# A change to a kernel

A Trainium2 kernel in raw Bass. Each change is traced through the code before it is run; then its result is given, and at the end why.

## The inputs

From the reference program:

~~~python
kernel_name = 'mk_gnn_preln_d4_gnn_r32_f04e7c'
~~~

The reference program's inputs, by name, type and shape:

~~~text
x: float32 [3125, 256]
src: int32 [50000]
dst: int32 [50000]
edge_attr_64: float32 [50000, 64]
edge_type_8: int32 [50000]
edge_weight: float32 [50000]
L0_gnn_weight: float32 [8, 256, 256]
L0_gnn_h_bias: float32 [256]
L0_gnn_loop_weight: float32 [256, 256]
L1_gnn_W1_self: float32 [256, 512]
L1_gnn_W1_neigh: float32 [256, 512]
L1_gnn_b1: float32 [512]
L1_gnn_W2_pool: float32 [512, 512]
L1_gnn_b2_pool: float32 [512]
L1_gnn_W2_self: float32 [512, 512]
L1_gnn_W2_neigh: float32 [512, 512]
L1_gnn_b2: float32 [512]
L1_gnn_W3_neigh: float32 [512, 512]
L1_gnn_b3: float32 [512]
L1_gnn_W4_self: float32 [512, 512]
L1_gnn_W4_neigh: float32 [512, 512]
L1_gnn_b4: float32 [512]
L1_gnn_W_fc: float32 [512, 256]
L1_gnn_b_fc: float32 [256]
L2_gnn_weight: float32 [256, 256]
L3_gnn_weight: float32 [320, 256]
L3_gnn_bias: float32 [256]
~~~

## The kernel

This version passes the check below. Parts that the changes do not touch are left out, as marked.

~~~python
from contextlib import ExitStack
import numpy as np
import concourse.bass as bass
from concourse import mybir
F32 = mybir.dt.float32
BF16 = mybir.dt.bfloat16
I32 = mybir.dt.int32
ALU = mybir.AluOpType
ACT = mybir.ActivationFunctionType
P = 128
UN = 5
def build_gnn(nc, x_in, src_in, dst_in, attr_in, type_in, weight_in,
              w0_in, b0_in, loop_in,
              w1s_in, w1n_in, b1_in, wp_in, bp_in, w2s_in, w2n_in, b2_in, w3_in, b3_in,
              w4s_in, w4n_in, b4_in, wfc_in, bfc_in, wl2_in, wl3_in, bl3_in, out):
    N, D = x_in.shape
    (E,) = src_in.shape
    R = w0_in.shape[0]
    HID = w1s_in.shape[1]
    DE = attr_in.shape[1]
    T = 5 * (-(-N // (P * 5)))
    NP = T * P
    TI = T // UN
    CAP = 41
    SPW = 32
    GB = 8
    ROUNDS = 2 * GB * (-(-(E // P + T) // (2 * GB)))
    RI = ROUNDS // (2 * GB)
    RC = ROUNDS + CAP
    EP = max(p for p in range(1, P + 1) if E % p == 0)
    EC = E // EP
    HC = 40
    HS = EC // HC
    assert EC % HC == 0 and HS % 2 == 0
    ZROW = NP
    REC = 3 * SPW + 3
    SPILLS = T + -(-E // SPW)
    KD, KH = D // P, HID // P
    EPS = 1e-5
    HALF = float(np.float32(0.5) ** np.float32(0.5))
    SLOTS2 = [u % 2 for u in range(UN)]
    USES = [3, 2]
    with ExitStack() as ctx:
        def sb(name, shape, dt=F32):
            return ctx.enter_context(nc.sbuf_tensor(name, shape, dt))
        def sem(name):
            return ctx.enter_context(nc.semaphore(name))
        def sems(prefix, names):
            return {n: sem(f"{prefix}_{n}") for n in names.split()}
        def dram(name, shape, dt=F32):
            return nc.dram_tensor(name, shape, dt)
# ... lines 52 to 65 left out
        acc = sb("acc", [P, T * HID])
        H = sb("H", [P, T, HID])
        G = sb("G", [P, GB, HID])
        attr_sum = sb("attr_sum", [P, T, DE])
        idx = sb("idx", [P, 2, RC], I32)
        wt = sb("wt", [P, RC])
        round_tile = sb("round_tile", [1, RC], I32)
        wreg = sb("wreg", [P, 3 * KH * HID])
        tile_in = sb("tile_in", [P, 2, HID])
        tile_T = sb("tile_T", [P, 2, HID])
        stats = sb("stats", [P, T, 6])
        mv = sb("mv", [P, T, 2])
        std = sb("std", [P, T])
        rstd = sb("rstd", [P, T])
        nmr = sb("nmr", [P, T])
        recs = sb("recs", [P, T, 3], I32)
        node_of = sb("node_of", [P, T], I32)
        degf = sb("degf", [P, T])
        startf = sb("startf", [P, T])
        outdeg = sb("outdeg", [P, T])
        win_at = sb("win_at", [P, T], I32)
        attr_at = sb("attr_at", [P, T], I32)
        attr_lo = sb("attr_lo", [P, T])
        attr_hi = sb("attr_hi", [P, T])
        attr_atf = sb("attr_atf", [P, T])
        pool_at2 = sb("pool_at2", [P, 1], I32)
        ones_row = sb("ones_row", [1, P])
        rdeg = sb("rdeg", [P, T])
        rdeg1 = sb("rdeg1", [P, T])
        norm_in = sb("norm_in", [P, T])
        norm_out = sb("norm_out", [P, T])
# ... lines 97 to 102 left out
        ident = sb("ident", [P, P])
# ... lines 104 to 122 left out
        ps_T = [ctx.enter_context(nc.psum_tensor(f"ps_T{i}", [P, HID], F32)) for i in range(2)]
        ps_o = [ctx.enter_context(nc.psum_tensor(f"ps_o{i}", [P, HID], F32)) for i in range(5)]
        ps_m = ctx.enter_context(nc.psum_tensor("ps_m", [P, HID], F32))
        acc512 = acc[:, :].rearrange("p (t f) -> p t f", t=T)
        acc256 = acc[:, 0:T * D].rearrange("p (t f) -> p t f", t=T)
        POOL_AT = [*range(3 * UN, 5 * UN), *range(2 * UN), 13, 14, 10, 11, 12]
# ... lines 129 to 135 left out
        wl2 = wreg[:, 0:KD * D].rearrange("p (k n) -> p k n", k=KD)
# ... lines 137 to 139 left out
        UPPER = T * D
# ... lines 141 to 164 left out
        def fold_buf(i):
            a = KH * D + i * KH * HID
            return Hflat[:, a:a + KH * HID].rearrange("p (k n) -> p k n", k=KH)
        f_left, f_leftT, f_F, f_M, f_S = [fold_buf(i) for i in range(5)]
        f_row = Hflat[0:1, KH * D + 5 * KH * HID:KH * D + 5 * KH * HID + 2 * HID].rearrange("p (a n) -> p a n", a=2)
        f_bias = tile_in[:, :, :].rearrange("p s f -> p (s f)").rearrange("p (a k n) -> p a k n", a=2, k=KH)
        f_bcol = stats[:, 0:4, 0:4]
        ld = sems("ld", "edges x zero_x w0 loopw zero tail rec keys nodes x2 l2 l3")
        pr = sems("pr", "const hot hist sums carry key turned pos placed nodes norm x flat out_counts out_stored out_in norm_in")
        win_in = [sem(f"win_in{i}") for i in range(TI)]
        spb = sems("spb", "run dve window stored")
        ea = sems("ea", "at in step sum dve load window")
        fo = sems("fo", "turned lhs done out left right bias bcol")
        made = "in turned lhs mm"
        L = {"t0": sems("t0", f"{made} out kept sent0 sent1"), "tm": sems("tm", "out kept"),
             "thp": sems("thp", f"{made} out kept"), "tv": sems("tv", f"{made} out"),
             "tg": sems("tg", "out"),
             "t2": sems("t2", f"{made} out"), "t3": sems("t3", "out"), "ro": sems("ro", f"{made} kept out")}
        SENDERS = "tm thp tv tg t2 t3 ro".split()
        sent = [sem(f"sent{u}") for u in range(UN)]
        gather_in = [[sem(f"gather_in{h}_{u}") for u in range(GB)] for h in range(2)]
        rows_in = [sem(f"rows_in{h}") for h in range(2)]
        acc_done = sem("acc_done")
        SPL = [sems(f"spl{n}", "dve load row") for n in range(7)]
        dve_chain = sem("dve_chain")
        act_chain = sem("act_chain")
        ln_var = sem("ln_var")
        ln_std = sem("ln_std")
        ln_ready = sem("ln_ready")
        whole = sem("whole")
        PER_PASS = GB + ROUNDS
        MARKS = 24
        mark = sb("mark", [1, MARKS])
        HOT0 = 3
        SPB_AT, SPB_PER = 2, 13
        EA_AT, EA_PER = 2, 9
        FOLD = [(w4s_in, [(f_wfc, f_F, 0, D)]),
# ... lines 202 to 207 left out
        FOLD_BIAS = {1: ((2, 3), [biasA]), 4: ((0, 1), [biasC, biasB])}
        FOLDED = sum(v.shape[0] // P * len(outs) for v, outs in FOLD) + 3
        class Chain:
            def __init__(self, eng, s):
                self.eng, self.sem, self.base, self.n = eng, s, 0, 0
            def __call__(self, ins):
                ins.then_inc(self.sem, 1)
                self.n += 1
            def sync(self):
                self.eng.wait_ge(self.sem, self.base + self.n)
            def link(self, ins):
                self(ins)
                self.sync()
        def w(eng, s, v):
            if not isinstance(v, int) or v > 0:
                eng.wait_ge(s, v)
        def apart(eng):
            eng.nop(nofuse=True)
        def loop(eng, n, body, chain=None, first=0, head=1, tail=0):
            start = chain.n if chain else 0
            for i in range(first, first + head):
                body(i)
            done = chain.n if chain else 0
            per = (done - start) // head if chain else 0
            at = first + head
            if n - tail > at:
                with eng.Fori(at, n - tail) as i:
                    if chain:
                        chain.base, chain.n = (i - at) * per + done, 0
                    body(i)
                    if chain:
                        assert chain.n == per
                if chain:
                    chain.base, chain.n = 0, done + (n - tail - at) * per
            for i in range(n - tail, n):
                body(i)
        def is_last(i, u):
            return isinstance(i, int) and i == TI - 1 and u == UN - 1
        def previous(i, u):
            return (i, u - 1) if u else (i - 1, UN - 1)
        def following(i, u):
            return (i, u + 1) if u + 1 < UN else (i + 1, 0)
        def with_next(now, ahead=None, before=None):
            def body(i):
                for u in range(UN):
                    more = not is_last(i, u)
                    j, v = following(i, u)
                    if before and more:
                        before(j, v)
                    if ahead and more and v:
                        ahead(j, v)
                    now(i, u)
                    if ahead and more and not v:
                        ahead(j, v)
            return body
        def slot_sent(eng, ph, i, u):
            if not (isinstance(i, int) and i == 0):
                eng.wait_ge(sent[u], 16 * (SENDERS.index(ph) * TI + i))
        def lag(u):
            return 1 if u == 0 else 2
        def gathered(wide, h, u):
            return G[:, u, 0:HID] if wide == HID else G[:, u, h * D:(h + 1) * D]
        def slot_uses(i, u):
            if isinstance(i, int) and i == 0:
                return u
            return (i - 1) * USES[u % 2] + u // 2 + (UN if u % 2 == 0 else 0)
        block = ctx.enter_context(nc.Block())
        @block.sync
        def _(sp):
# ... lines 277 to 280 left out
            FT = N // P
# ... lines 282 to 307 left out
            def row_numbers(n):
                kind = 1 if n == 0 else 0
                def body(i):
                    for h in range(2):
                        for u in range(GB):
                            w(sp, gather_in[h][u], (n * RI + i) * 16)
                        sp.dma_start(slot_idx[:, h, :], idx[:, kind, bass.ds(i * 2 * GB + h * GB, GB)])\
                            .then_inc(rows_in[h], 16)
                loop(sp, RI, body)
# ... lines 317 to 330 left out
        def _(po):
# ... lines 332 to 379 left out
            def scatter(ph, table, width, rows=None, **bound):
                for t in range(T):
                    po.wait_ge(L[ph]["out"], t + 1)
                    po.indirect_dma_start(out=table, out_offset=bass.IndirectOffsetOnAxis(ap=node_of[:, t:t + 1], axis=0),
                                          in_=rows(t) if rows else G[:, t % UN, 0:width], in_offset=None, **bound).then_inc(sent[t % UN], 16)
                for u in range(UN):
                    po.wait_ge(sent[u], 16 * TI * (SENDERS.index(ph) + 1))
            def gathers(n, table, width):
# ... lines 388 to 391 left out
                            po.tensor_copy(pool_at2[:, :], attr_at[:, bass.ds(i - 1, 1)]).then_inc(ea["at"], 1)
# ... lines 393 to 409 left out
                S = SPL[n]
# ... lines 411 to 421 left out
            def spill_attributes():
                with po.If(q_total):
                    with po.Fori(0, q_total) as q:
                        po.wait_ge(ea["dve"], q * EA_PER + 1)
                        po.dma_start(sp_rec[:, :], spill[bass.ds(q, 1), :, :].rearrange("q p c -> p (q c)"))\
                            .then_inc(ea["load"], 16)
                        po.wait_ge(ea["dve"], q * EA_PER + 1 + EA_AT)
                        apart(po)
                        po.indirect_dma_start(out=sp_attr, out_offset=None, in_=attr_row,
                                              in_offset=bass.IndirectOffsetOnAxis(ap=sp_at[:, :], axis=1))\
                            .then_inc(ea["window"], 16)
# ... lines 433 to 448 left out
        def _(act):
            ch = Chain(act, act_chain)
            def roots(n):
                act.wait_ge(ln_var, n + 1)
                act.activation(std[:, :], std[:, :], ACT.Sqrt).then_inc(ln_std, 1)
            def tile_turned(i, u, per=1):
                T_, s = i * UN + u, u % 2
                w(act, S["mm"], (T_ + 1 - lag(u)) * per)
                act.wait_ge(S["turned"], T_ + 1)
                act.activation(tile_T[:, s, :], ps_T[s][:, :], ACT.Copy).then_inc(S["lhs"], 1)
            def folded_in(n, tile):
                last = act.value_load(ends[0:1, bass.ds(tile, 1)], min_val=1, max_val=ROUNDS)
                act.wait_ge(acc_done, n * PER_PASS + GB + last)
                apart(act)
            def spilled(n):
                with act.If(act_q_total):
                    act.wait_ge(whole, n + 1)
            roots(0)
            S = L["t0"]
            act.wait_ge(ln_ready, 1)
            def go_in(i, u, tile=None, ago=None):
                T_ = i * UN + u if tile is None else tile
                w(act, S["turned"], T_ + 1 - (ago or lag(u)))
                apart(act)
                act.activation(tile_in[:, u % 2, 0:D], x[:, T_, :], ACT.Relu, bias=nmr[:, bass.ds(T_, 1)],
                               scale=rstd[:, bass.ds(T_, 1)]).then_inc(S["in"], 1)
            def turned0(i, u, tile=None, ago=None):
                T_ = i * UN + u if tile is None else tile
                w(act, S["mm"], (T_ + 1 - (ago or lag(u))) * 5)
                act.wait_ge(S["turned"], T_ + 1)
                act.activation(tile_T[:, u % 2, 0:D], ps_T[u % 2][:, 0:D], ACT.Copy).then_inc(S["lhs"], 1)
            def rows_out(i, u, tile=None):
                T_ = i * UN + u if tile is None else tile
# ... lines 482 to 492 left out
            def first_tiles(t):
                go_in(0, 0, t, 1)
                turned0(0, 0, t, 1)
                rows_out(0, 0, t)
# ... lines 497 to 510 left out
            for n, (v, outs) in enumerate(FOLD):
                rows = v.shape[0]
                if n:
                    act.wait_ge(fo["turned"], turned)
                act.dma_start(f_left[:, 0:rows // P, :], v.rearrange("(m p) k -> p m k", p=P)).then_inc(fo["left"], 16)
                for k in range(KH):
                    act.wait_ge(fo["turned"], turned + 1)
                    if n and k == 0:
                        act.wait_ge(fo["done"], done)
                    act.activation(f_leftT[:, k, 0:rows], ps_T[k % 2][:, 0:rows], ACT.Copy).then_inc(fo["lhs"], 1)
                    turned += 1
                for (_, dest, lo, width) in outs:
                    for m in range(rows // P):
                        done += 1
                        act.wait_ge(fo["done"], done)
                        act.activation(dest[:, m, lo:lo + width], ps_o[m][:, 0:width], ACT.Copy).then_inc(fo["out"], 1)
                if n in FOLD_BIAS:
                    pair, dests = FOLD_BIAS[n]
                    if n == 4:
                        act.wait_ge(fo["turned"], turned)
                    act.wait_ge(fo["bias"], 16 * 6)
                    for a, b in enumerate(pair):
                        for k in range(KH):
# ... lines 534 to 537 left out
                    for dest in dests:
                        done += 1
                        act.wait_ge(fo["done"], done)
                        act.activation(dest[:, :], ps_m[:, :], ACT.Copy).then_inc(fo["out"], 1)
            act_q_total = act.value_load(small_i[0:1, 3, 0:1], min_val=0, max_val=SPILLS)
            roots(1)
            S = L["tm"]
            act.wait_ge(ln_ready, 2)
            def rows_h(i):
                for u in range(UN):
                    T_ = i * UN + u
                    slot_sent(act, "tm", i, u)
                    apart(act)
                    act.activation(G[:, u, 0:D], x[:, T_, :], ACT.Relu, bias=nmr[:, bass.ds(T_, 1)],
                                   scale=rstd[:, bass.ds(T_, 1)]).then_inc(S["out"], 1)
                    act.activation(H[:, T_, 0:D], x[:, T_, :], ACT.Relu, bias=nmr[:, bass.ds(T_, 1)],
                                   scale=rstd[:, bass.ds(T_, 1)]).then_inc(S["kept"], 1)
            loop(act, TI, rows_h)
            act.wait_ge(S["kept"], T)
            S = L["thp"]
            spilled(1)
            def pool_in(i, u):
                T_, s = i * UN + u, u % 2
                folded_in(1, T_)
                w(act, S["turned"], T_ + 1 - lag(u))
                apart(act)
                act.activation(tile_in[:, s, 0:D], H[:, T_, 0:D], ACT.Copy).then_inc(S["in"], 1)
                act.activation(tile_in[:, s, D:2 * D], acc256[:, T_, :], ACT.Identity, scale=rdeg[:, bass.ds(T_, 1)])\
                    .then_inc(S["in"], 1)
            def pool_turned(i, u):
                tile_turned(i, u, 2)
            def pool_out(i, u):
                T_, bank = i * UN + u, 2 * (u % 2)
                act.wait_ge(S["mm"], 2 * T_ + 1)
                at = POOL_AT[T_] if isinstance(i, int) else T_ - 2 * UN
                apart(act)
                act.activation(acc512[:, at, :], ps_o[bank][:, :], ACT.Relu).then_inc(S["out"], 1)
                act.wait_ge(S["mm"], 2 * T_ + 2)
                apart(act)
                act.activation(H[:, T_, :], ps_o[bank + 1][:, :], ACT.Copy).then_inc(S["kept"], 1)
            pool_in(0, 0)
            pool_turned(0, 0)
            loop(act, TI, with_next(pool_out, pool_turned, pool_in), head=2, tail=1)
            act.wait_ge(S["kept"], T)
            S = L["tv"]
            spilled(2)
            def max_tile(i, u):
                T_, s = i * UN + u, u % 2
                folded_in(2, T_)
                w(act, S["turned"], T_ + 1 - lag(u))
                apart(act)
                act.activation(tile_in[:, s, :], acc512[:, T_, :], ACT.Copy).then_inc(S["in"], 1)
                tile_turned(i, u)
                act.wait_ge(S["mm"], T_ + 1)
                apart(act)
                act.activation(H[:, T_, :], ps_o[u][:, :], ACT.Copy).then_inc(S["out"], 1)
            loop(act, TI, with_next(max_tile))
            roots(2)
            S = L["t2"]
            act.wait_ge(ln_ready, 3)
            def in2(i, u):
                T_ = i * UN + u
                w(act, S["turned"], T_ + 1 - lag(u))
                apart(act)
                act.activation(tile_in[:, u % 2, 0:D], x[:, T_, :], ACT.Relu, bias=nmr[:, bass.ds(T_, 1)],
                               scale=rstd[:, bass.ds(T_, 1)]).then_inc(S["in"], 1)
            def out2(i, u):
                if isinstance(i, int) and i == 0 and u == 0:
                    return
                i, u = previous(i, u)
                slot_sent(act, "t2", i, u)
                act.wait_ge(S["mm"], i * UN + u + 1)
                act.activation(G[:, u, 0:D], ps_o[u][:, 0:D], ACT.Copy).then_inc(S["out"], 1)
            in2(0, 0)
            loop(act, TI, with_next(out2, before=in2), tail=1)
            out2(TI, 0)
            act.wait_ge(pr["norm"], 1)
            act.activation(normtmp[:, :, :], normtmp[:, :, :], ACT.Sqrt).then_inc(pr["norm"], 1)
            roots(3)
            S = L["t3"]
            act.wait_ge(ln_ready, 4)
            def rows3(i):
                for u in range(UN):
                    T_ = i * UN + u
                    slot_sent(act, "t3", i, u)
                    apart(act)
                    act.activation(G[:, u, 0:D], x[:, T_, :], ACT.Relu, bias=nmr[:, bass.ds(T_, 1)],
                                   scale=rstd[:, bass.ds(T_, 1)]).then_inc(S["out"], 1)
            loop(act, TI, rows3)
            S = L["ro"]
            act.wait_ge(pr["norm_in"], 1)
            spilled(6)
            def last_tile(i, u):
                T_, s = i * UN + u, u % 2
                folded_in(6, T_)
                w(act, S["turned"], T_ + 1 - lag(u))
                apart(act)
                act.activation(tile_in[:, s, 0:D], acc256[:, T_, :], ACT.Identity, scale=norm_in[:, bass.ds(T_, 1)])\
                    .then_inc(S["in"], 1)
                act.activation(tile_in[:, s, D:D + DE], attr_sum[:, T_, :], ACT.Identity, scale=norm_in[:, bass.ds(T_, 1)])\
                    .then_inc(S["in"], 1)
                w(act, S["mm"], T_ + 1 - lag(u))
                act.wait_ge(S["turned"], T_ + 1)
                act.activation(tile_T[:, s, 0:D], ps_T[s][:, 0:D], ACT.Copy).then_inc(S["lhs"], 1)
                act.activation(tile_T[0:DE, s, D:D + P], ps_T[s][0:DE, D:D + P], ACT.Copy).then_inc(S["lhs"], 1)
                act.wait_ge(S["mm"], T_ + 1)
                apart(act)
                act.activation(acc256[:, T_, :], ps_o[u][:, 0:D], ACT.Relu).then_inc(S["kept"], 1)
            loop(act, TI, with_next(last_tile))
        @block.tensor
        def _(pe):
            pe.wait_ge(pr["const"], 8)
            def turn(S, T_, s, widths, n_in=1):
                pe.wait_ge(S["in"], (T_ + 1) * n_in)
                for k, width in enumerate(widths):
                    mm = pe.transpose(ps_T[s][0:width, k * P:(k + 1) * P], tile_in[:, s, k * P:k * P + width], ident[:, :])
                mm.then_inc(S["turned"], 1)
            def count(step, s, first):
                pe.wait_ge(pr["hot"], HOT0 + step * 2 + 2)
                for c in range(HC):
                    mm = pe.matmul(ps_m[0:T, 0:P], hi_hot[:, s, c, :], lo_hot[:, s, c, :],
                                   start=first and c == 0, stop=c == HC - 1, skip_group_check=True)
                mm.then_inc(pr["hist"], 1)
            S = L["t0"]
            def turn0(i, u, tile=None, ago=None):
                T_ = i * UN + u if tile is None else tile
                w(pe, S["lhs"], T_ + 1 - (ago or lag(u)))
                turn(S, T_, u % 2, [P] * KD)
            def multiply0(i, u, tile=None):
                T_ = i * UN + u if tile is None else tile
                s = u % 2
                pe.wait_ge(S["lhs"], T_ + 1)
                for c in range(4):
                    w(pe, S["out"], (T_ - 1) * 4 + c + 1)
# ... lines 672 to 676 left out
                for k in range(KD):
                    pe.matmul(ps_o[4][:, 0:D], tile_T[:, s, k * P:(k + 1) * P], loopw[:, k, :], start=k == 0, stop=False)
                pe.matmul(ps_o[4][:, 0:D], ident[:, :], x[:, T_, :], start=False, stop=True).then_inc(S["mm"], 1)
            def first_tiles(t):
                turn0(0, 0, t, 1)
                for s in range(2):
                    count(t * 2 + s, s, isinstance(t, int) and s == 0)
                if isinstance(t, int):
                    pe.wait_ge(ld["loopw"], 1)
                multiply0(0, 0, t)
            loop(pe, UN, first_tiles)
            pe.wait_ge(pr["sums"], 1)
            pe.matmul(ps_m[0:T, 0:2], upper, tot, start=True, stop=True).then_inc(pr["carry"], 1)
            pe.wait_ge(pr["key"], 1)
            for a, row in enumerate((0, 3, 4)):
                mm = pe.transpose(ps_m[:, P + a * 32:P + a * 32 + T], hist[:, row, :], ident[0:T, 0:T])
            mm.then_inc(pr["turned"], 1)
            turn0(1, 0)
            loop(pe, TI, with_next(multiply0, before=turn0), first=1, tail=1)
            pe.wait_ge(S["out"], 4 * T)
            pe.wait_ge(S["kept"], T)
            def count_src(i):
                count(HS + i, 0, isinstance(i, int))
# ... lines 700 to 703 left out
            for n, (v, outs) in enumerate(FOLD):
                rows = v.shape[0]
                pe.wait_ge(fo["left"], 16 * (n + 1))
                for k in range(KH):
                    if turned >= 2:
                        pe.wait_ge(fo["lhs"], turned - 1)
                    for m in range(rows // P):
                        mm = pe.transpose(ps_T[k % 2][:, m * P:(m + 1) * P], f_left[:, m, k * P:(k + 1) * P], ident[:, :])
# ... lines 712 to 725 left out
                if n in FOLD_BIAS:
                    bcol += 2 * KH
                    pe.wait_ge(fo["bcol"], bcol)
                    pe.wait_ge(fo["out"], out_n)
                    def add(a, right, width, first, last=False):
                        for k in range(KH):
                            mm = pe.matmul(ps_m[:, 0:width], f_bias[:, a, k, :], right[:, k, 0:width],
                                           start=first and k == 0, stop=last and k == KH - 1, skip_group_check=True)
                        return mm
                    def add_row(r, width):
                        return pe.matmul(ps_m[:, 0:width], ones_row[:, :], f_row[0:1, r, 0:width],
                                         start=False, stop=True, skip_group_check=True)
# ... lines 738 to 742 left out
                    else:
                        add(0, f_S, HID, True)
                        add(1, f_M, HID, False, True).then_inc(fo["done"], 1)
                        out_n += 1
                        pe.wait_ge(fo["out"], out_n)
# ... lines 748 to 751 left out
            def pool_and_y():
                S = L["thp"]
                def turn_next(i, u):
                    w(pe, S["lhs"], i * UN + u + 1 - lag(u))
                    turn(S, i * UN + u, u % 2, [P] * KH, 2)
                def multiply(i, u):
                    T_, s = i * UN + u, u % 2
                    pe.wait_ge(S["lhs"], T_ + 1)
                    for bank, weights, row, free in ((2 * s, w_hp, biasB, "out"), (2 * s + 1, w_y, biasC, "kept")):
                        w(pe, S[free], T_ + 1 - lag(u))
                        for k in range(KH):
                            pe.matmul(ps_o[bank][:, :], tile_T[:, s, k * P:(k + 1) * P], weights[:, k, :],
                                      start=k == 0, stop=False)
                        pe.matmul(ps_o[bank][:, :], ones_row[:, :], row[0:1, :], start=False, stop=True).then_inc(S["mm"], 1)
                turn_next(0, 0)
                loop(pe, TI, with_next(multiply, before=turn_next), tail=1)
                pe.wait_ge(S["out"], T)
                pe.wait_ge(S["kept"], T)
            def product(ph, widths, weights, wide, lhs_per=1, n_in=1, row=None, add=None, free="out", ahead=True):
                S = L[ph]
                def turn_next(i, u):
                    w(pe, S["lhs"], (i * UN + u + 1 - lag(u)) * lhs_per)
                    turn(S, i * UN + u, u % 2, widths, n_in)
                def multiply(i, u):
                    T_, s = i * UN + u, u % 2
                    pe.wait_ge(S["lhs"], (T_ + 1) * lhs_per)
                    w(pe, S[free], T_ + 1 - UN)
                    for k, width in enumerate(widths):
                        mm = pe.matmul(ps_o[u][:, 0:wide], tile_T[0:width, s, k * P:(k + 1) * P], weights[0:width, k, :],
                                       start=k == 0, stop=row is None and add is None and k == len(widths) - 1)
                    if row is not None:
                        mm = pe.matmul(ps_o[u][:, 0:wide], ones_row[:, :], row, start=False, stop=True)
                    if add is not None:
                        mm = pe.matmul(ps_o[u][:, 0:wide], ident[:, :], add[:, T_, :], start=False, stop=True)
                    mm.then_inc(S["mm"], 1)
                def own(i, u):
                    turn_next(i, u)
                    multiply(i, u)
                if ahead:
                    turn_next(0, 0)
                    loop(pe, TI, with_next(multiply, before=turn_next), tail=1)
                else:
                    loop(pe, TI, with_next(own))
                pe.wait_ge(S[free], T)
            pe.wait_ge(fo["out"], out_n)
            pool_and_y()
            product("tv", [P] * KH, w_v, HID, add=H, ahead=False)
            pe.wait_ge(ld["l2"], 16)
            product("t2", [P] * KD, wl2, D)
            pe.wait_ge(ld["l3"], 48)
            product("ro", [P] * KD + [DE], wl3, D, lhs_per=2, n_in=2, row=biasC[0:1, 0:D], free="kept", ahead=False)
        @block.vector
        def _(ve):
            ch = Chain(ve, dve_chain)
            marks = (mark[:, k:k + 1] for k in range(MARKS))
            bc = lambda a, n: a.unsqueeze(2).to_broadcast([a.shape[0], a.shape[1], n])
            ve.wait_ge(pr["const"], 8)
            ch(ve.tensor_copy(iota_f[:, :], iota_i[:, :]))
            ch(ve.tensor_copy(part_f[:, :], part_i[:, :]))
            ch(ve.tensor_copy(iota_b, iota_i[:, :]))
            ch(ve.memset(idx[:, 0, :], ZROW))
# ... lines 813 to 825 left out
            ve.scalar_tensor_tensor(out=e3i[:, :, 1], in0=edge_i[:, 1, :], scalar=float(R), in1=edge_i[:, 2, :],
                                    op0=ALU.mult, op1=ALU.add).then_inc(pr["hot"], 1)
            ve.tensor_copy(e3[:, :, 2], edge_i[:, 3, :].bitcast(F32)).then_inc(pr["hot"], 1)
            def layer_norm(n):
                def sums(i):
                    for u in range(UN):
                        ch(ve.bn_stats(stats[:, i * UN + u, :], x[:, i * UN + u, :]))
                loop(ve, TI, sums, ch)
                ch.sync()
                for t in range(T):
                    ch(ve.bn_aggr(mv[:, t, :], stats[:, t, :]))
                ch.sync()
                ve.tensor_scalar(std[:, :], mv[:, :, 1], EPS, None, ALU.add).then_inc(ln_var, 1)
                ve.wait_ge(ln_std, n + 1)
                ch.link(ve.reciprocal(rstd[:, :], std[:, :]))
                if n == 3:
                    ch.link(ve.tensor_tensor(rstd[:, :], rstd[:, :], norm_out[:, :], ALU.mult))
                ve.scalar_tensor_tensor(out=nmr[:, :], in0=mv[:, :, 0], scalar=-1.0, in1=rstd[:, :],
                                        op0=ALU.mult, op1=ALU.mult).then_inc(ln_ready, 1)
            ve.wait_ge(ld["x"], 32)
            layer_norm(0)
            ve.wait_ge(ld["w0"], 16 * (R + 2))
            ve.tensor_scalar(loopw, loopw, HALF, None, ALU.mult).then_inc(ld["loopw"], 1)
            def hot(a, step, s):
                at = bass.ds(step * HC, HC)
                ve.tensor_tensor(lo_hot[:, s, :, :], bc(edge_b[:, 2 * a, at], P),
                                 iota_b[0:EP, :].unsqueeze(1).to_broadcast([EP, HC, P]), ALU.is_equal)\
                    .then_inc(pr["hot"], 1)
                ve.tensor_tensor(hi_hot[:, s, :, :], bc(edge_b[:, 2 * a + 1, at], T),
                                 iota_b[0:EP, 0:T].unsqueeze(1).to_broadcast([EP, HC, T]), ALU.is_equal)\
                    .then_inc(pr["hot"], 1)
            def hot_dst(i):
                for s in range(2):
                    w(ve, pr["hist"], i * 2 + s - 1)
                    hot(0, i * 2 + s, s)
# ... lines 861 to 874 left out
            ve.tensor_copy(hist[:, 4, :], hist[:, 7, :]).then_inc(pr["key"], 1)
            ve.wait_ge(pr["turned"], 1)
            for a in range(3):
                ch(ve.tensor_copy(cols[:, a, :], ps_m[:, P + a * 32:P + a * 32 + T]))
# ... lines 879 to 982 left out
            def tile_turned(S, wide, last=None):
                def step(i, u):
                    T_, s = i * UN + u, u % 2
                    w(ve, S["mm"], T_ + 1 - lag(u))
                    ve.wait_ge(S["turned"], T_ + 1)
                    ve.tensor_copy(tile_T[:, s, 0:wide], ps_T[s][:, 0:wide]).then_inc(S["lhs"], 1)
                    if last:
                        ve.tensor_copy(tile_T[0:last, s, wide:wide + P], ps_T[s][0:last, wide:wide + P]).then_inc(S["lhs"], 1)
                return step
            def rounds(n, wide, kind, beside=None, head=1, turns=RI, between=None):
                view = acc256 if wide == D else acc512
                piece = T * wide // GB
                for k in range(GB):
                    ve.memset(acc[:, k * piece:(k + 1) * piece], 0.0).then_inc(acc_done, 1)
                def fold_in(t, row, weight):
                    if kind == "weighted":
                        return ve.scalar_tensor_tensor(out=view[:, t, :], in0=row, scalar=weight, in1=view[:, t, :],
                                                       op0=ALU.mult, op1=ALU.add)
                    return ve.tensor_tensor(view[:, t, :], view[:, t, :], row, ALU.max if kind == "max" else ALU.add)
                def body(i):
                    for h in range(2):
                        first = i * 2 * GB + h * GB
                        _, tiles = nc.values_load_multi_w_load_instructions(
                            round_tile[0:1, bass.ds(first, GB)], engines=[ve.engine], min_val=0, max_val=T - 1,
                            skip_runtime_bounds_check_because="the numbers of tiles, written by this program")
                        for u in range(GB):
                            ve.wait_ge(gather_in[h][u], (n * RI + i + 1) * 16)
                            ve.wait_ge(acc_done, n * PER_PASS + GB + first + u)
                            fold_in(tiles[u], gathered(wide, h, u), wt[:, bass.ds(first + u, 1)]).then_inc(acc_done, 1)
                def body_beside(i):
                    if beside:
                        beside(i)
                    body(i)
                loop(ve, turns, body_beside, head=head)
                if between:
                    between()
                    loop(ve, RI, body, first=turns, head=0)
                ve.wait_ge(acc_done, (n + 1) * PER_PASS)
                S = SPL[n]
                ve.memset(next(marks), 0.0).then_inc(S["dve"], 1)
                with ve.If(q_total):
                    with ve.Fori(0, q_total) as q:
                        ve.wait_ge(S["load"], q * 16 + 16)
                        apart(ve)
                        t = ve.value_load(sp_rec[0:1, 3 * SPW:3 * SPW + 1], min_val=0, max_val=T - 1)
                        at = SPW if n == 0 else 0
                        with ve.Fori(0, SPW) as j:
                            m = q * SPW + j
                            ve.wait_ge(S["dve"], m * 2 + 1)
                            ve.tensor_copy(sp_idx[:, :], sp_rec[:, bass.ds(j + at, 1)]).then_inc(S["dve"], 1)
                            ve.wait_ge(S["row"], m * 16 + 16)
                            fold_in(t, G[:, 0, 0:wide], sp_rec[:, bass.ds(j + 2 * SPW, 1)].bitcast(F32))\
                                .then_inc(S["dve"], 1)
                            ve.wait_ge(S["dve"], m * 2 + 3)
                ve.memset(next(marks), 0.0).then_inc(whole, 1)
            def hot_src(i):
                ve.wait_ge(pr["hist"], HS + i)
                hot(1, i, 0)
            def bias_and_counts():
                ve.wait_ge(ld["x2"], 16)
                ch.link(ve.tensor_tensor(x[:, :, :], x[:, :, :], biasA[:, 0:D].unsqueeze(1).to_broadcast([P, T, D]), ALU.add))
                ve.wait_ge(pr["hist"], 2 * HS)
                ve.tensor_copy(src_counts, ps_m[0:T, 0:P]).then_inc(pr["out_counts"], 1)
            rounds(0, D, "sum", hot_src, turns=HS, between=bias_and_counts)
            x2 = x[:, :, :].rearrange("p t f -> p (t f)")
# ... lines 1048 to 1050 left out
            def attributes(i):
                if isinstance(i, int) and i < 2:
                    return
                st = Chain(ve, ea["step"])
                st.base = (i - 2) * 3
                at = bass.ds(i - 2, 1)
                st.link(ve.tensor_scalar(mask[:, 0, :], iota_f[:, 0:CAP], attr_lo[:, at], None, ALU.is_ge))
                st.link(ve.scalar_tensor_tensor(out=mask[:, 1, :], in0=iota_f[:, 0:CAP], scalar=attr_hi[:, at],
                                                in1=mask[:, 0, :], op0=ALU.is_lt, op1=ALU.mult))
                ve.wait_ge(ea["in"], (i - 1) * 16)
                av = attr_win.rearrange("p (j f) -> p j f", f=DE)
                st.link(ve.tensor_tensor(av, av, bc(mask[:, 1:2, :].rearrange("p a j -> p (a j)"), DE), ALU.mult))
                ve.tensor_reduce(attr_sum[:, i - 2, :], attr_win.rearrange("p (j f) -> p f j", f=DE),
                                 mybir.AxisListType.X, ALU.add).then_inc(ea["sum"], 1)
            def spill_attributes():
                ve.wait_ge(ea["sum"], T)
                ve.memset(next(marks), 0.0).then_inc(ea["dve"], 1)
                with ve.If(q_total):
                    with ve.Fori(0, q_total) as q:
                        sc = Chain(ve, ea["dve"])
                        sc.base = q * EA_PER + 1
                        ve.wait_ge(ea["load"], q * 16 + 16)
                        apart(ve)
                        t = ve.value_load(sp_rec[0:1, 3 * SPW:3 * SPW + 1], min_val=0, max_val=T - 1)
                        sc.link(ve.tensor_scalar(sp_f[:, 2:3], sp_rec[:, 3 * SPW + 1:3 * SPW + 2], float(E - SPW), None, ALU.min))
                        sc(ve.tensor_scalar(sp_at[:, :], sp_f[:, 2:3], float(DE), None, ALU.mult))
                        assert sc.n == EA_AT
                        sc.link(ve.tensor_tensor(sp_f[:, 3:4], sp_rec[:, 3 * SPW + 1:3 * SPW + 2], sp_f[:, 2:3], ALU.subtract))
                        sc(ve.tensor_tensor(sp_f[:, 0:1], sp_f[:, 3:4], sp_rec[:, 3 * SPW + 2:3 * SPW + 3], ALU.add))
                        sc.link(ve.tensor_scalar(sp_m[:, 0, :], iota_f[:, 0:SPW], sp_f[:, 3:4], None, ALU.is_ge))
                        sc.link(ve.scalar_tensor_tensor(out=sp_m[:, 1, :], in0=iota_f[:, 0:SPW], scalar=sp_f[:, 0:1],
                                                        in1=sp_m[:, 0, :], op0=ALU.is_lt, op1=ALU.mult))
                        ve.wait_ge(ea["window"], q * 16 + 16)
                        av = sp_attr.rearrange("p (j f) -> p j f", f=DE)
                        sc.link(ve.tensor_tensor(av, av, bc(sp_m[:, 1:2, :].rearrange("p a j -> p (a j)"), DE), ALU.mult))
                        sc.link(ve.tensor_reduce(sp_sum[:, :], sp_attr.rearrange("p (j f) -> p f j", f=DE),
                                                 mybir.AxisListType.X, ALU.add))
                        sc.link(ve.tensor_tensor(attr_sum[:, t, :], attr_sum[:, t, :], sp_sum[:, :], ALU.add))
                        assert sc.n == EA_PER
# ... lines 1090 to 1092 left out
            for u in range(UN):
                ve.wait_ge(sent[u], 16 * TI * (SENDERS.index("thp") + 1))
            rounds(2, HID, "max")
            ve.wait_ge(L["tv"]["in"], T)
# ... lines 1097 to 1099 left out
            def g_rows(i):
                for u in range(UN):
                    T_ = i * UN + u
                    ch.link(ve.tensor_tensor(H[:, T_, D:2 * D], H[:, T_, D:2 * D], acc512[:, T_, D:2 * D], ALU.add))
                    slot_sent(ve, "tg", i, u)
                    ve.scalar_tensor_tensor(out=G[:, u, 0:D], in0=H[:, T_, D:2 * D], scalar=rdeg1[:, bass.ds(T_, 1)],
                                            in1=biasA[:, D:2 * D], op0=ALU.mult, op1=ALU.add).then_inc(L["tg"]["out"], 1)
            loop(ve, TI, g_rows, ch)
            ch.link(ve.tensor_tensor(H[:, :, 0:D], H[:, :, 0:D], acc512[:, :, 0:D], ALU.add))
            ch.link(ve.tensor_tensor(H[:, :, 0:D], H[:, :, 0:D], bc(rdeg1[:, :], D), ALU.mult))
            ch.link(ve.tensor_tensor(x[:, :, :], x[:, :, :], H[:, :, 0:D], ALU.add))
            rounds(4, D, "sum", attributes, head=2)
            for i in range(RI, T + 2):
                attributes(i)
            spill_attributes()
            ch.link(ve.tensor_tensor(acc256, acc256, bc(rdeg[:, :], D), ALU.mult))
            ch.link(ve.tensor_tensor(x2, x2, acc2, ALU.add))
            layer_norm(2)
            S = L["t2"]
            loop(ve, TI, with_next(tile_turned(S, D)))
            ve.wait_ge(pr["out_in"], 16 * T)
            ve.tensor_scalar(normtmp[:, 1, :], outdeg[:, :], 1.0, None, ALU.max).then_inc(pr["norm"], 1)
            rounds(5, D, "weighted")
            ve.wait_ge(pr["norm"], 2)
            ve.reciprocal(norm_in[:, :], normtmp[:, 0, :]).then_inc(pr["norm_in"], 1)
            ch(ve.reciprocal(norm_out[:, :], normtmp[:, 1, :]))
            ch.link(ve.scalar_tensor_tensor(out=x2, in0=acc2, scalar=0.0, in1=x2, op0=ALU.max, op1=ALU.add))
            layer_norm(3)
            rounds(6, D, "sum")
            for t in range(T):
                ve.wait_ge(L["ro"]["kept"], t + 1)
                ve.tensor_tensor(acc256[:, t, :], acc256[:, t, :], x[:, t, :], ALU.add).then_inc(L["ro"]["out"], 1)
_INS = ['x', 'src', 'dst', 'edge_attr_64', 'edge_type_8', 'edge_weight',
        'L0_gnn_weight', 'L0_gnn_h_bias', 'L0_gnn_loop_weight',
        'L1_gnn_W1_self', 'L1_gnn_W1_neigh', 'L1_gnn_b1', 'L1_gnn_W2_pool', 'L1_gnn_b2_pool',
        'L1_gnn_W2_self', 'L1_gnn_W2_neigh', 'L1_gnn_b2', 'L1_gnn_W3_neigh', 'L1_gnn_b3',
        'L1_gnn_W4_self', 'L1_gnn_W4_neigh', 'L1_gnn_b4', 'L1_gnn_W_fc', 'L1_gnn_b_fc',
        'L2_gnn_weight', 'L3_gnn_weight', 'L3_gnn_bias']
def kernel(**inputs):
    import concourse.bacc as _bacc
# ... lines 1140 to 1143 left out
    for name in _INS:
        a = np.ascontiguousarray(inputs[name])
        arrays[f"in_{name}_dram"] = a
        args.append(nc.dram_tensor(f"in_{name}_dram", a.shape, _mybir.dt.from_np(a.dtype), kind="ExternalInput").ap())
    args.append(nc.dram_tensor("out_0_dram", arrays["in_x_dram"].shape, F32, kind="ExternalOutput").ap())
# ... lines 1149 to 1152 left out
~~~

## The check

Each version is built for the chip and then run in the instruction-level simulator with its race detector on. The run must end, and the outputs must be finite and agree with the reference within bounds. A version can fail by a data race, a semaphore race, a deadlock, NaN or inf, wrong values, a read of memory that it has not written, or a refusal by the build. The simulator fills memory that was never written with NaN and refuses most reads of bytes that still belong to an earlier tile. The race detector takes semaphore waits and drains, with what follows from them, as order. Queue order serves between TensorE's matmuls and transposes, except in the row-tile case below; on another engine it does not order a compute instruction's write after an earlier compute instruction's read, whatever the distance. It also counts as data races, when nothing orders them, two engines on one PSUM bank and 32-partition quadrant, reads included; two matmuls from different row tiles of one tiling mode into one bank and quadrant; and two Pool instructions in which different Q7 cores both read or both write the same 16 partitions, the cores being counted from each operand's start partition. A wait on an engine's compute instruction covers its earlier compute instructions. Most reads of SBUF or PSUM bytes last written under another tensor's name are refused, padding included.

## Change 1, to the kernel above

~~~diff
--- before.py
+++ after.py
@@ -78,6 +78,9 @@
         std = sb("std", [P, T])
         rstd = sb("rstd", [P, T])
         nmr = sb("nmr", [P, T])
+        row_sum = sb("row_sum", [P, T])
+        neg_mean = sb("neg_mean", [P, T])
+        squares = sb("squares", [P, T])
         recs = sb("recs", [P, T, 3], I32)
         node_of = sb("node_of", [P, T], I32)
         degf = sb("degf", [P, T])
@@ -179,7 +182,8 @@
         L = {"t0": sems("t0", f"{made} out kept sent0 sent1"), "tm": sems("tm", "out kept"),
              "thp": sems("thp", f"{made} out kept"), "tv": sems("tv", f"{made} out"),
              "tg": sems("tg", "out"),
-             "t2": sems("t2", f"{made} out"), "t3": sems("t3", "out"), "ro": sems("ro", f"{made} kept out")}
+             "t2": sems("t2", f"in added moments centred turned lhs mm kept out"),
+             "t3": sems("t3", "in added moments kept out"), "ro": sems("ro", f"{made} kept out")}
         SENDERS = "tm thp tv tg t2 t3 ro".split()
         sent = [sem(f"sent{u}") for u in range(UN)]
         gather_in = [[sem(f"gather_in{h}_{u}") for u in range(GB)] for h in range(2)]
@@ -592,38 +596,44 @@
                 apart(act)
                 act.activation(H[:, T_, :], ps_o[u][:, :], ACT.Copy).then_inc(S["out"], 1)
             loop(act, TI, with_next(max_tile))
+            def moments(S, n, i, u, **scaled):
+                T_, s = i * UN + u, u % 2
+                at = bass.ds(T_, 1)
+                folded_in(n, T_)
+                act.activation(tile_in[:, s, 0:D], acc256[:, T_, :], **scaled).then_inc(S["in"], 1)
+                act.wait_ge(S["added"], T_ + 1)
+                apart(act)
+                act.activation(x[:, T_, :], ps_o[u][:, 0:D], ACT.Copy, accum_out=row_sum[:, at]).then_inc(S["moments"], 1)
+                act.wait_ge(S["moments"], T_ * 3 + 1)
+                apart(act)
+                act.activation(neg_mean[:, at], row_sum[:, at], ACT.Identity, scale=-1.0 / D).then_inc(S["moments"], 1)
+                act.wait_ge(S["moments"], T_ * 3 + 2)
+                apart(act)
+                act.activation(tile_in[:, s, D:2 * D], x[:, T_, :], ACT.Square, bias=neg_mean[:, at],
+                               accum_out=squares[:, at]).then_inc(S["moments"], 1)
+            spilled(4)
+            def tile2(i, u):
+                S = L["t2"]
+                T_, s = i * UN + u, u % 2
+                moments(S, 4, i, u, func=ACT.Identity, scale=rdeg[:, bass.ds(T_, 1)])
+                act.activation(tile_in[:, s, 0:D], x[:, T_, :], ACT.Relu, bias=neg_mean[:, bass.ds(T_, 1)]).then_inc(S["centred"], 1)
+                act.wait_ge(S["turned"], T_ + 1)
+                act.activation(tile_T[:, s, 0:D], ps_T[s][:, 0:D], ACT.Copy).then_inc(S["lhs"], 1)
+                act.wait_ge(S["mm"], T_ + 1)
+                apart(act)
+                act.activation(acc256[:, T_, :], ps_m[:, 0:D], ACT.Copy).then_inc(S["kept"], 1)
+            loop(act, TI, with_next(tile2))
             roots(2)
-            S = L["t2"]
-            act.wait_ge(ln_ready, 3)
-            def in2(i, u):
-                T_ = i * UN + u
-                w(act, S["turned"], T_ + 1 - lag(u))
-                apart(act)
-                act.activation(tile_in[:, u % 2, 0:D], x[:, T_, :], ACT.Relu, bias=nmr[:, bass.ds(T_, 1)],
-                               scale=rstd[:, bass.ds(T_, 1)]).then_inc(S["in"], 1)
-            def out2(i, u):
-                if isinstance(i, int) and i == 0 and u == 0:
-                    return
-                i, u = previous(i, u)
-                slot_sent(act, "t2", i, u)
-                act.wait_ge(S["mm"], i * UN + u + 1)
-                act.activation(G[:, u, 0:D], ps_o[u][:, 0:D], ACT.Copy).then_inc(S["out"], 1)
-            in2(0, 0)
-            loop(act, TI, with_next(out2, before=in2), tail=1)
-            out2(TI, 0)
             act.wait_ge(pr["norm"], 1)
             act.activation(normtmp[:, :, :], normtmp[:, :, :], ACT.Sqrt).then_inc(pr["norm"], 1)
+            spilled(5)
+            def tile3(i, u):
+                S = L["t3"]
+                T_ = i * UN + u
+                moments(S, 5, i, u, func=ACT.Relu)
+                act.activation(acc256[:, T_, :], x[:, T_, :], ACT.Relu, bias=neg_mean[:, bass.ds(T_, 1)]).then_inc(S["kept"], 1)
+            loop(act, TI, with_next(tile3))
             roots(3)
-            S = L["t3"]
-            act.wait_ge(ln_ready, 4)
-            def rows3(i):
-                for u in range(UN):
-                    T_ = i * UN + u
-                    slot_sent(act, "t3", i, u)
-                    apart(act)
-                    act.activation(G[:, u, 0:D], x[:, T_, :], ACT.Relu, bias=nmr[:, bass.ds(T_, 1)],
-                                   scale=rstd[:, bass.ds(T_, 1)]).then_inc(S["out"], 1)
-            loop(act, TI, rows3)
             S = L["ro"]
             act.wait_ge(pr["norm_in"], 1)
             spilled(6)
@@ -797,7 +807,25 @@
             pool_and_y()
             product("tv", [P] * KH, w_v, HID, add=H, ahead=False)
             pe.wait_ge(ld["l2"], 16)
-            product("t2", [P] * KD, wl2, D)
+            def add_to_x(S, i, u):
+                T_, s = i * UN + u, u % 2
+                pe.wait_ge(S["in"], T_ + 1)
+                pe.matmul(ps_o[u][:, 0:D], ident[:, :], tile_in[:, s, 0:D], start=True, stop=False)
+                pe.matmul(ps_o[u][:, 0:D], ident[:, :], x[:, T_, :], start=False, stop=True).then_inc(S["added"], 1)
+            def tile2(i, u):
+                S = L["t2"]
+                T_, s = i * UN + u, u % 2
+                add_to_x(S, i, u)
+                pe.wait_ge(S["centred"], T_ + 1)
+                for k in range(KD):
+                    mm = pe.transpose(ps_T[s][:, k * P:(k + 1) * P], tile_in[:, s, k * P:(k + 1) * P], ident[:, :])
+                mm.then_inc(S["turned"], 1)
+                pe.wait_ge(S["lhs"], T_ + 1)
+                for k in range(KD):
+                    mm = pe.matmul(ps_m[:, 0:D], tile_T[:, s, k * P:(k + 1) * P], wl2[:, k, :], start=k == 0, stop=k == KD - 1)
+                mm.then_inc(S["mm"], 1)
+            loop(pe, TI, with_next(tile2))
+            loop(pe, TI, with_next(lambda i, u: add_to_x(L["t3"], i, u)))
             pe.wait_ge(ld["l3"], 48)
             product("ro", [P] * KD + [DE], wl3, D, lhs_per=2, n_in=2, row=biasC[0:1, 0:D], free="kept", ahead=False)
         @block.vector
@@ -838,8 +866,6 @@
                 ve.tensor_scalar(std[:, :], mv[:, :, 1], EPS, None, ALU.add).then_inc(ln_var, 1)
                 ve.wait_ge(ln_std, n + 1)
                 ch.link(ve.reciprocal(rstd[:, :], std[:, :]))
-                if n == 3:
-                    ch.link(ve.tensor_tensor(rstd[:, :], rstd[:, :], norm_out[:, :], ALU.mult))
                 ve.scalar_tensor_tensor(out=nmr[:, :], in0=mv[:, :, 0], scalar=-1.0, in1=rstd[:, :],
                                         op0=ALU.mult, op1=ALU.mult).then_inc(ln_ready, 1)
             ve.wait_ge(ld["x"], 32)
@@ -1112,19 +1138,29 @@
             for i in range(RI, T + 2):
                 attributes(i)
             spill_attributes()
-            ch.link(ve.tensor_tensor(acc256, acc256, bc(rdeg[:, :], D), ALU.mult))
-            ch.link(ve.tensor_tensor(x2, x2, acc2, ALU.add))
-            layer_norm(2)
-            S = L["t2"]
-            loop(ve, TI, with_next(tile_turned(S, D)))
+            def centred_rows(ph, n):
+                S = L[ph]
+                ve.wait_ge(S["kept"], T)
+                ve.tensor_scalar(std[:, :], squares[:, :], 1.0 / D, EPS, ALU.mult, ALU.add).then_inc(ln_var, 1)
+                ve.wait_ge(ln_std, n + 1)
+                ch.link(ve.reciprocal(rstd[:, :], std[:, :]))
+                if n == 3:
+                    ch.link(ve.tensor_tensor(rstd[:, :], rstd[:, :], norm_out[:, :], ALU.mult))
+                def rows(i):
+                    for u in range(UN):
+                        T_ = i * UN + u
+                        slot_sent(ve, ph, i, u)
+                        ve.tensor_scalar(G[:, u, 0:D], acc256[:, T_, :], rstd[:, bass.ds(T_, 1)], None, ALU.mult).then_inc(S["out"], 1)
+                loop(ve, TI, rows)
+                ve.wait_ge(S["out"], T)
+            centred_rows("t2", 2)
             ve.wait_ge(pr["out_in"], 16 * T)
             ve.tensor_scalar(normtmp[:, 1, :], outdeg[:, :], 1.0, None, ALU.max).then_inc(pr["norm"], 1)
             rounds(5, D, "weighted")
             ve.wait_ge(pr["norm"], 2)
             ve.reciprocal(norm_in[:, :], normtmp[:, 0, :]).then_inc(pr["norm_in"], 1)
             ch(ve.reciprocal(norm_out[:, :], normtmp[:, 1, :]))
-            ch.link(ve.scalar_tensor_tensor(out=x2, in0=acc2, scalar=0.0, in1=x2, op0=ALU.max, op1=ALU.add))
-            layer_norm(3)
+            centred_rows("t3", 3)
             rounds(6, D, "sum")
             for t in range(T):
                 ve.wait_ge(L["ro"]["kept"], t + 1)
~~~

### Trace

1. The diff in order.
- Three new SBUF tensors `row_sum`, `neg_mean`, `squares`, each [P, T].
- `L["t2"]` gains `added moments centred kept`; `L["t3"]` gains `in added moments kept`.
- ACT: `in2`, `out2`, `rows3` go. `moments`, `tile2`, `tile3` come, touching `tile_in`, `ps_o[u]`, `x`, `tile_T`, `ps_T[s]`, `ps_m`, `acc256`. `roots(2)` and `roots(3)` move behind the tile loops.
- PE: `product("t2")` goes. `add_to_x`, `tile2` and a t3 loop come.
- DVE: the `n == 3` branch leaves `layer_norm`. `centred_rows` replaces both late norms, the two updates of `x`, and the `ps_T` copies.

2. Sizes. `POOL_AT` has 10+10+5 = 25 entries, so T = 25, TI = 5. `g_rows` and `tile_in[:, s, D:2 * D]` fit HID = 2D. A PSUM tile holds HID fp32 values; with HID = 512 it is one 2 KiB bank, and 2+5+1 tensors make eight. The new SBUF is 3 x 100 bytes per partition before padding, small. Printed semaphores: 13+17+5+4+7+8, then L = 8+2+6+5+1+9+5+6 = 42, then 5+16+2+1+21+6, giving 147 of the 256 on the core, of which some are reserved. Some declarations are left out, but eight more leave room.

3. `x` in t2. DVE last writes it in `ch.link(ve.tensor_tensor(x..., H...))`, before the memsets of `rounds(4)`. ACT waits in `folded_in(4, T_)` for `4 * PER_PASS + GB + last`, then increments `in`. PE waits `in >= T_+1` before reading `x[:, T_, :]`. ACT overwrites `x[:, T_, :]` only after `added >= T_+1`. Tile 0 uses 1 and 1, tile 12 uses 13 and 13, tile 24 uses 25 and 25. Read and overwrite are both ordered.

4. The accumulator chain on ACT. Is `row_sum` or `x` read too early? The Copy raises `moments` to 3T+1, and ACT waits that before the Identity reads `row_sum`. The Identity makes 3T+2, awaited before Square reads `neg_mean`; Square makes 3T+3, and the next tile's first number is 3(T+1)+1. For tiles 0, 12 and 24 the waits are 1/2, 37/38 and 73/74. The Relu after Square reads `x` and `neg_mean`, both complete at 3T+2. Every first read of the three new tensors follows its own write.

5. `tile_in`. The first half is written by Identity (or Relu in t3), read by the PE identity matmul, then in t2 overwritten by the centred Relu. Could that overwrite meet the PE read? ACT has waited `added >= T_+1`, on the second matmul, and that covers the first. Square writes the other half, which nobody reads in this phase, and PE transposes only columns 0 to 2P = D. Within one i, tile T+2 reuses slot s. Its first write follows `turned >= T_+1` in t2, or `added >= T_+1` in t3. At the tv to t2 border ACT waited `turned` for every tv tile. At u = 4 to u = 0 both tiles use slot 0: tile 5 follows tile 4, whose `turned` wait is also past. Square's write into slot 0 by tile 4 is covered for tile 5 by the `moments >= 16` wait that precedes tile 5's Square.

6. PSUM. PE writes `ps_o[u]`, ACT reads it after `added`. The next write of that bank is five tiles later behind an `in` that ACT issues after its read; a wait on that instruction covers the read. `ps_m` is written after `lhs`, read by ACT after `mm >= T_+1`, and rewritten only after `centred >= T_+2` and the next `lhs`, which lie behind that read. `ps_T[s]` is written after `centred`, read after `turned`; its next writer waits for a later `centred`. DVE no longer touches these banks here. No simultaneous bank and quadrant access appears. Each accumulation opens with `start=True` and has its own bank.

7. `tile_T`. PE reads it for tile T, ACT waits `mm >= T_+1` at the end of that tile, and only then comes the next write. Closed even for adjacent use of slot 0.

8. `acc256` overwritten in place while DVE is still folding other tiles. For tile T, `ends` gives the count of its last round, and each fold waits for the previous `acc_done`, so the wait covers that tile's folds. Spilled folds may hit any tile; `spilled(4)` waits `whole >= 5` when `act_q_total` is nonzero, and `rounds` raises `whole` to 5 after them. ACT's own read of `acc256[:, T_, :]` precedes `in`, PE's wait, and `added`, which ACT awaits before the write. Later DVE waits `kept >= 25` before reading. `rounds(5)` clears `acc` after `out >= 25`, which completes those reads. How `ends` treats padding rounds is left out.

9. Does the t3 loop meet leftovers? ACT rewrites `squares` in t3 while DVE read them in t2: `roots(2)` waits `ln_var >= 3`, raised by that very DVE read. DVE then rewrites `std` only after `ln_std >= 3` and the linked reciprocal. `neg_mean` and `x` reads of t2 precede `centred`, PE's transpose and the awaited `turned`. In t3 the last Square and the `ro` write to `tile_in[:, 0, D:D+DE]` are both on ACT; `roots(3)` waits `ln_var >= 4`, raised after `kept >= 25`, which covers Square. Ordered.

10. `G`. DVE writes `G[:, u, 0:D]` for i = 0 without a `sent` wait. Its own fold reads are complete at `acc_done >= (n + 1) * PER_PASS`; spill reads end with waits on `dve`. Pool's sends of the previous phase end before its gathers, since `scatter` waits all five `sent`. For i = 1 in t2, SENDERS index 5 gives 16*(25+1) = 416, one send past the 400 of earlier phases. At i = 4 it is 464. In t3 they are 496 and 544. Pool waits `out >= t+1` for each, and DVE is now the only incrementer.

11. Deadlock. For t2: DVE folds, ACT and PE finish tiles, `kept` reaches 25, DVE raises `ln_var` to 3, ACT runs `roots(2)`, DVE writes rows, then raises `norm` to 1. ACT waits `norm` only after `roots(2)`. It makes `norm` 2, and DVE takes that after `rounds(5)`. For t3: ACT needs `rounds(5)` folds, PE its t3 loop; DVE waits `kept` after `norm_in`. PE waits `ld["l3"]` only after t3. No cycle among printed waits. The loader's waits for l2 and l3 are left out; `mm` of t2 still rises once per tile to 25, but `in` and `out` now rise at other moments.

12. Values. `squares` is the sum of (x-mean)^2, scaled by 1/D plus EPS, as before. Relu((x-mean)*r) equals r*Relu(x-mean) for positive r, and a row scale commutes with the product by `wl2`. In t3 `rstd` is multiplied by the positive `norm_out`; the unlinked reciprocal of `norm_out` is covered by the following `ch.link`. t3's Relu of `acc256` added to `x` matches the removed max-and-add, and t2's `scale=rdeg` matches the removed multiply. Padding rows give variance at least 0, so EPS keeps the root nonzero.

13. Legality. ACT reads PSUM and writes SBUF fp32; PE writes PSUM only; DVE `tensor_scalar` takes a [P, 1] scalar. The ScalarE page of the Trainium skill lists Square and an accumulator output among what ACTIVATE supports. The aliases of `attr_win`, `mask` and `sp_attr` are left out; ACT now uses `tile_in` and `tile_T` beside the attribute work, and that overlap cannot be judged.

14. No fault follows from the printed lines. The riskiest new access is ACT's in-place write of `acc256[:, T_, :]` during `rounds(4)`, closed by `folded_in`, `spilled(4)` and `act.wait_ge(S["added"], T_ + 1)`. The remaining doubt is hidden aliases and the loader's waits. The forecast is a pass.

Verdict before the run: it passes the check (chance of passing: 83 in 100).

### Result

The version passed the check.

## Why change 1 passed

A near version failed with a data race:

~~~text
RaceCondition: Single-core race (core 0)
WRITE(acc) without proper synchronization with prior op READ(acc) which is DVE instruction #2669, but this WRITE is only synchronized with DVE instructions through #2668.
Prior Instruction I-13620 : DVE TensorScalarPtr out=[dt.float32@G_set:[[4096, 128], [1, 256]]] in=[dt.float32@acc_set:R[DVE_tmp_13627][[12800, 128], [1, 256]], dt.float32@rstd_set:R[DVE_tmp_13631][[25, 128], [1, 1]]] op0=AluOpType.mult reverse0=False op1=AluOpType.bypass reverse1=False apply_transpose=False is_tensor_scalar_addr=False is_scalar_tensor_tensor=False is_tensor_tensor_scan=False negate_second_output=False  update:S[t2_out]++1
[cut]
~~~

From that version to this one:

~~~diff
--- before.py
+++ after.py
@@ -1153,4 +1153,5 @@
                         ve.tensor_scalar(G[:, u, 0:D], acc256[:, T_, :], rstd[:, bass.ds(T_, 1)], None, ALU.mult).then_inc(S["out"], 1)
                 loop(ve, TI, rows)
+                ve.wait_ge(S["out"], T)
             centred_rows("t2", 2)
             ve.wait_ge(pr["out_in"], 16 * T)
~~~

The easiest place to break is the end of `centred_rows`. Each row step reads `acc256[:, T_, :]`, and `rounds(5, D, "weighted")` then clears the same buffer with `ve.memset(acc[...], 0.0)`, a write after a read on one engine. The rule comes from the check: queue order on VectorE does not order that write. `ve.wait_ge(S["out"], T)` does. Only DVE raises `out`, once per tile, so 25 means that every row read has finished. The same line serves t3 before `rounds(6, D, "sum")`.

The near version lacks only this line. Its message names the `TensorScalarPtr` that reads `acc` with `rstd` and updates `t2_out`, DVE instruction #2669, and says that the write to `acc` is synchronized only through #2668.

The likely pair follows from the remaining waits. The last `slot_sent` (i = 4, u = 4) waits for `sent[4]` at 384, which needs tile 19's send and so covers the row steps up to tile 19. The first uncovered read is tile 20's, columns 5120 to 5375. With pieces of 800 columns, the memset with k = 6 (4800 to 5599) overwrites it. The message does not print the writer or the tile.

Elsewhere, `folded_in`, `spilled` and the `added` wait protect ACT's in-place write of `acc256`.

On a chip. No chip run of this version is shown, and a pass in the simulator leaves that open.

The trace in hindsight. The forecast was right. Step 8 decided it with "`rounds(5)` clears `acc` after `out >= 25`, which completes those reads"; step 14 ranked another access as riskiest, though the near version broke at this one.

Step 10 is false: "SENDERS index 5 gives 16*(25+1) = 416, one send past the 400 of earlier phases". `t2` has index 4, so earlier phases leave 320 and i = 1 waits 336. "At i = 4 it is 464" should be 384; "In t3 they are 496 and 544" should be 416 and 464. Its conclusion holds.

The pass settles, for the simulator and only on the paths that this run took, the doubts over left-out lines: padding rounds in `ends` (step 8), the loader's waits (step 11) and the aliases (step 13).

To carry over. When a change makes a VectorE loop read a buffer that a later VectorE memset clears, look for a wait on the last reads' own semaphore. Compute how far any remaining slot wait reaches, since here it would have covered only the tiles up to 19.
